# A change to a kernel

A Trainium2 kernel in raw Bass. Each change is traced through the code before it is run; then its result is given, and at the end why.

## The inputs

From the reference program:

~~~python
kernel_name = 'mk_adaln_d1_jaxref_r8_27b5dc'
~~~

The reference program's inputs, by name, type and shape:

~~~text
L0_attn_x: float32 [2, 2048, 256]
L0_attn_Wq: float32 [256, 256]
L0_attn_bq: float32 [256]
L0_attn_Wk: float32 [256, 256]
L0_attn_bk: float32 [256]
L0_attn_Wv: float32 [256, 256]
L0_attn_bv: float32 [256]
L0_attn_Wg: float32 [256, 256]
L0_attn_bg: float32 [256]
L0_attn_Wo: float32 [256, 256]
L0_attn_bo: float32 [256]
L0_ffn_W_up: float32 [1024, 256]
L0_ffn_W_gate: float32 [1024, 256]
L0_ffn_W_down: float32 [256, 1024]
L0_c: float32 [2, 256]
L0_wmod: float32 [256, 1536]
~~~

## The kernel

This version passes the check below. Parts that the changes do not touch are left out, as marked.

~~~python
import numpy as np
import concourse.bass as bass
from concourse import mybir
from contextlib import ExitStack
F32 = mybir.dt.float32
F16 = mybir.dt.float16
ALU = mybir.AluOpType
ACT = mybir.ActivationFunctionType
P = 128
B, T, D = 2, 2048, 256
H = 16
DK = D // H
CS = 64
E = 1024
DC = D // P
EC = E // P
TILES = 2
GT = TILES * P
CH = GT // CS
GROUPS = B * T // GT
FIRST = 5
ABS_CUTS = 2
WARM_UP = 12
PAIRS = EC // 2
QF = 64
QH = QF // DK
QUADS = D // QF
QW = QF + QH
LN_EPS = 1e-5
Q_EPS = 1e-8
DEN_EPS = 1e-6
S_N = 2.0 ** 5
S_W = 2.0 ** 10
S_O = 2.0 ** 4
S_H = 2.0 ** -7
S_QKVG = S_N * S_W
S_Y = S_O * S_W
# ... lines 38 to 51 left out
    return rope, mask, np.eye(P, dtype=np.float32)
def block_kernel(nc, x, w_attn, w_out, b_attn, b_out, w_up, w_gate, w_down, c_t, w_mod,
                 rope_t, mask_t, ident_t, batch_t, out):
    ctx = ExitStack()
    with ctx:
        def sb(name, shape, dt=F32):
            return ctx.enter_context(nc.sbuf_tensor(name, shape, dt))
        def sem(name):
            return ctx.enter_context(nc.semaphore(name))
# ... lines 61 to 71 left out
        bo_rows = sb("bo_rows", [P, D])
# ... lines 73 to 77 left out
        cb_scale = sb("cb_scale", [P, DC, B])
        sb_shift = sb("sb_shift", [P, DC, B])
        gates = sb("gates", [B, 2 * D])
        gate_sign = sb("gate_sign", [B, 2 * D])
        gate_abs = sb("gate_abs", [B, 2 * D])
        gb_scaled = sb("gb_scaled", [P, B, D])
        bo_scaled = sb("bo_scaled", [P, D])
        wa_hi = sb("wa_hi", [P, B, DC, 4 * D], F16)
        wa_lo = sb("wa_lo", [P, B, DC, 4 * D], F16)
        wo_hi = sb("wo_hi", [P, B, DC, D], F16)
        wo_lo = sb("wo_lo", [P, B, DC, D], F16)
        bias_a = sb("bias_a", [P, 4 * D], F16)
        bias_o = sb("bias_o", [P, D], F16)
        pick_a = sb("pick_a", [P, B, P], F16)
        pick_o = sb("pick_o", [P, B, P], F16)
        abs_sums = sb("abs_sums", [P, 3, ABS_CUTS])
        scale3 = sb("scale3", [P, 3])
        thr = sb("thr", [P, 2, 3])
        tanh_scale = sb("tanh_scale", [P, 1])
        prod3 = sb("prod3", [P, 2])
        ga_rows = sb("ga_rows", [P, B, D])
# ... lines 99 to 104 left out
        x_res = sb("x_res", [P, 2, TILES, D])
# ... lines 106 to 126 left out
        o_lo = sb("o_lo", [P, DC, GT], F16)
# ... lines 128 to 140 left out
        bank = [ctx.enter_context(nc.psum_tensor(f"bank{i}", [P, 512], F32)) for i in range(8)]
# ... lines 142 to 148 left out
        ps_y = bank[5][:, :].rearrange("p (s d) -> p s d", s=TILES)
# ... lines 150 to 157 left out
        xr_loaded = [sem(f"xr_loaded{i}") for i in range(2)]
# ... lines 159 to 161 left out
        mod_cols, gate_rows, shift_made, sa_made = sem("mod_cols"), sem("gate_rows"), sem("shift_made"), sem("sa_made")
        ca_made, second_made, gates_spread = sem("ca_made"), sem("second_made"), sem("gates_spread")
        gates_part, gates_made = sem("gates_part"), sem("gates_made")
        bias_sum, bias_hi, bias_lo = sem("bias_sum"), sem("bias_hi"), sem("bias_lo")
        wa_hi_made, wa_lo_made, wo_scl, wo_hi_made, wo_lo_made = [
            sem(n) for n in ("wa_hi_made", "wa_lo_made", "wo_scl", "wo_hi_made", "wo_lo_made")]
        bo_scl, bo_hi_made, bo_lo_made = sem("bo_scl"), sem("bo_hi_made"), sem("bo_lo_made")
        abs_made, abs_added, scale_sum, scale_made, thr_made = [
            sem(n) for n in ("abs_made", "abs_added", "scale_sum", "scale_made", "thr_made")]
        below_made, ternary_made, gb_made = sem("below_made"), sem("ternary_made"), sem("gb_made")
        const_made, ga_spread = sem("const_made"), sem("ga_spread")
        picks_zeroed, picks_made = sem("picks_zeroed"), sem("picks_made")
        ln_stats = [sem(f"ln{i}_stats") for i in (1, 2)]
# ... lines 175 to 195 left out
        LAST = GROUPS - 1
        def h2_parts(g):
            return (n1_hi, n1_lo) if g == LAST else (h2_hi, h2_lo)
# ... lines 199 to 201 left out
        def need(eng, semaphore, value):
            if not isinstance(value, int) or value > 0:
                eng.wait_ge(semaphore, value)
        def on(i, g):
            return not isinstance(i, int) or 0 <= g < GROUPS
        def upto(i, g):
            return 2 * i + g + 1 if not isinstance(i, int) else max(0, min(g + 1, GROUPS))
        def steps(eng, step):
            for t in range(-1, FIRST):
                step(0, t)
            with eng.Fori(0, (GROUPS - 1 - FIRST) // 2) as i:
                step(i, FIRST)
                step(i, FIRST + 1)
            step(0, GROUPS - 1)
            step(0, GROUPS)
        @block.sync
        def _(sp):
            def load_x(i, g):
                need(sp, ln_done[0], TILES * upto(i, g - 2))
                sp.dma_start(x_in[:, g % 2], x_v[g % 2, i + g // 2]).then_inc(x_loaded[g % 2], 16)
            def load_rope(i, g):
                need(sp, rope_multiplied, TILES * upto(i, g - 2))
                sp.dma_start(rope[:, g % 2], rope_t[i + g // 2].rearrange("p (s c) -> p s c", s=TILES))\
                  .then_inc(rope_loaded[g % 2], 16)
# ... lines 226 to 242 left out
            def step(i, k):
                if on(i, k + 1) and k >= 1:
                    load_x(i, k + 1)
                if on(i, k + 1) and k >= 0:
                    load_rope(i, k + 1)
                if on(i, k):
                    need(sp, x1_made, upto(i, k - 2))
                    sp.dma_start(x_res[:, k % 2], x_v[k % 2, i + k // 2]).then_inc(xr_loaded[k % 2], 16)
                if on(i, k - 3):
                    d = k - 3
                    sp.wait_ge(out_made, upto(i, d))
                    sp.dma_start(out_v[d % 2, i + d // 2], out_sb[:, d % 2]).then_inc(stored[d % 2], 16)
# ... lines 255 to 262 left out
        @block.gpsimd
        def _(pool):
            nc.gpsimd.memset(ones[:], 1.0).then_inc(const_made, 1)
            nc.gpsimd.memset(mean_mat[:], 1.0 / (D * E)).then_inc(const_made, 1)
            nc.gpsimd.memset(minus_half[:], -0.5).then_inc(const_made, 1)
            nc.gpsimd.memset(pick_a[:], 0.0).then_inc(picks_zeroed, 1)
            nc.gpsimd.memset(pick_o[:], 0.0).then_inc(picks_zeroed, 1)
            nc.gpsimd.memset(state[:, :, CH - 1], 0.0).then_inc(const_made, 1)
            nc.gpsimd.memset(v_ext[:, :, :, :, QF:QW], 1.0).then_inc(const_made, 1)
            pool.wait_ge(picks_zeroed, 2)
            pool.wait_ge(const_made, 5)
            n = 0
            for b in range(B):
                for pick, value, rows in ((pick_a, S_N, (32 * b, 64 + 32 * b)), (pick_o, 2 * S_O, (64 * b, 64 * b + 32))):
                    for row in rows:
                        need(pool, picks_made, n)
                        nc.gpsimd.memset(pick[row:row + 1, b, :], value).then_inc(picks_made, 1)
                        n += 1
            pool.wait_ge(picks_made, n)
            def inverse_std(i, g, which):
                pool.wait_ge(ln_var[which], upto(i, g))
                nc.gpsimd.tensor_tensor(rstd[:, which], var_s[:, which], minus_half[:], ALU.pow)\
                  .then_inc(ln_rstd[which], 1)
            def setup(place):
                if place == "output weights":
                    pool.wait_ge(s_wo, 32)
                    for b in range(B):
                        pool.wait_ge(ga_spread, b + 1)
                        nc.gpsimd.tensor_tensor(wo_scaled[b], wo32[:], ga_rows[:, b:b + 1].broadcast_to([P, DC, D]), ALU.mult)\
                          .then_inc(wo_scl, 1)
                if place == "output split":
                    for b in range(B):
                        pool.wait_ge(wo_hi_made, b + 1)
                        nc.gpsimd.tensor_tensor(wo_lo[:, b], wo_scaled[b], wo_hi[:, b], ALU.subtract).then_inc(wo_lo_made, 1)
            def step(i, k):
                nxt, pr, at, ff, dn = k + 1, k, k - 1, k - 2, k - 3
                def add_state(c):
                    pool.wait_ge(kv_masked, 2 * (upto(i, at) - 1) + min(c, 1) + 1)
                    if c > 0:
                        pool.wait_ge(state_made, CH * (upto(i, at) - 1) + c)
                    halves = slice(DC * (c // 2), DC * (c // 2 + 1))
                    nc.gpsimd.tensor_tensor(state[:, at % 2, c], state[:, at % 2, (c - 1) % CH], kv_m[:, c % 2, halves], ALU.add)\
                      .then_inc(state_made, 1)
                def add_rope(s):
                    pool.wait_ge(rope_multiplied, TILES * (upto(i, pr) - 1) + s + 1)
                    nc.gpsimd.tensor_tensor(rot[:, s], rot[:, s], neg[:, s], ALU.add).then_inc(rope_added, 1)
                def split_hidden(f, p):
                    pool.wait_ge(hid_hi_made, PAIRS * (upto(i, f) - 1) + p + 1)
                    nc.gpsimd.tensor_tensor(hid_lo[:, f % 2, 2 * p:2 * p + 2], hid[:, p],
                                            hid_hi[:, f % 2, 2 * p:2 * p + 2], ALU.subtract).then_inc(hid_lo_made, 1)
                def divide(u):
                    pool.wait_ge(num_gated, 2 * (upto(i, at) - 1) + u + 1)
                    by_quad = lambda t: t.rearrange("p s (h u e d) -> p (s h) u e d", h=DC, u=2, e=QH)[:, :, u]
                    inverse = rden[:].rearrange("p s (h u e) -> p (s h) u e", h=DC, u=2)[:, :, u]
                    nc.gpsimd.tensor_tensor(by_quad(o[:]), by_quad(gated[:]),
                                            inverse.unsqueeze(3).broadcast_to([P, TILES * DC, QH, DK]), ALU.mult)\
                      .then_inc(o_made, 1)
                def add_up(g):
                    pool.wait_ge(y2_gated, upto(i, g))
                    need(pool, stored[g % 2], 16 * (i + g // 2))
                    nc.gpsimd.tensor_tensor(out_sb[:, g % 2], y2g[:], x1[:, g % 2], ALU.add).then_inc(out_made, 1)
                if k == GROUPS:
                    inverse_std(i, ff, 1)
                    split_hidden(dn, PAIRS - 1)
                    add_state(0)
                    add_state(1)
                    add_state(2)
                    add_state(3)
                    divide(0)
                    divide(1)
                    add_up(dn)
                    split_hidden(ff, 0)
                    inverse_std(i, at, 1)
                    for p in range(1, PAIRS):
                        split_hidden(ff, p)
                    split_hidden(at, 0)
                    split_hidden(at, 1)
                    add_up(ff)
                    split_hidden(at, 2)
                    return
                if on(i, dn):
                    split_hidden(dn, PAIRS - 1)
                if on(i, ff):
                    inverse_std(i, ff, 1)
                if on(i, at):
                    add_state(0)
                if k == 0:
                    inverse_std(i, nxt, 0)
                if on(i, at):
                    add_state(1)
                if on(i, pr):
                    add_rope(0)
                if k == 1:
                    setup("output weights")
                if on(i, at):
                    add_state(2)
                    add_state(3)
                if on(i, pr):
                    add_rope(1)
                if k == 1:
                    setup("output split")
                if on(i, nxt) and k != 0:
                    inverse_std(i, nxt, 0)
                if on(i, dn):
                    add_up(dn)
                if on(i, at):
                    divide(0)
                    divide(1)
                if on(i, ff):
                    split_hidden(ff, 0)
                    split_hidden(ff, 1)
                    split_hidden(ff, 2)
            steps(pool, step)
        @block.scalar
        def _(act):
            act.wait_ge(s_c, 16)
            nc.scalar.activation(c_th[:], c_sb[:], ACT.Tanh, scale=0.5).then_inc(c_tanh, 1)
            def sum_abs(m, cuts=range(ABS_CUTS)):
                act.wait_ge(s_wf[m], 16)
                width = DC * E // ABS_CUTS
                for q in cuts:
                    need(act, abs_made, ABS_CUTS * m + q)
                    nc.scalar.activation(abs_junk[:, 0:width], wf32[:, m, width * q:width * (q + 1)], ACT.Abs,
                                         accum_out=abs_sums[:, m, q:q + 1]).then_inc(abs_made, 1)
            def setup(place):
                if place == "norm turned":
                    act.wait_ge(ca_made, 1)
                    act.wait_ge(s_wa, 16)
                    for c in range(DC):
                        nc.scalar.activation(wa_hi[:, 0, c], wa32[:, c], ACT.Copy, scale=ca_scale[:, c, 0:1])\
                          .then_inc(wa_hi_made, 1)
                    for half in range(2):
                        act.wait_ge(bias_sum, half + 1)
                        nc.scalar.activation(bias_a[:, 512 * half:512 * (half + 1)], bank[half][:], ACT.Copy, scale=S_W)\
                          .then_inc(bias_hi, 1)
                        nc.scalar.activation(wa_hi[:, 1, half], wa32[:, half], ACT.Copy, scale=ca_scale[:, half, 1:2])\
                          .then_inc(wa_hi_made, 1)
                    sum_abs(0)
                    sum_abs(1, (0,))
                if place == "first exp":
                    sum_abs(1, (1,))
                    sum_abs(2)
                if place == "output weights":
                    for b in range(B):
                        act.wait_ge(gates_spread, b + 1)
                        nc.scalar.activation(ga_rows[:, b], ps_gates[b][:, 0:D], ACT.Copy, scale=0.25 * S_W).then_inc(ga_spread, 1)
                if place == "output split":
                    for b in range(B):
                        act.wait_ge(wo_scl, b + 1)
                        nc.scalar.activation(wo_hi[:, b], wo_scaled[b], ACT.Copy).then_inc(wo_hi_made, 1)
                    act.wait_ge(bo_scl, 2)
                    nc.scalar.activation(bias_o[:], bo_scaled[:], ACT.Copy).then_inc(bo_hi_made, 1)
                if place == "down gates":
                    act.wait_ge(thr_made, 5)
                    for b in range(B):
                        nc.scalar.activation(gb_scaled[:, b], ps_gates[b][:, D:2 * D], ACT.Copy, scale=prod3[:, 1:2]).then_inc(gb_made, 1)
            def step(i, k):
                nxt, pr, at, ff, dn = k + 1, k, k - 1, k - 2, k - 3
                def keys_exp(s):
                    act.wait_ge(neg_made, TILES * (upto(i, pr) - 1) + s + 1)
                    nc.scalar.activation(neg[:, s], neg[:, s], ACT.Exp).then_inc(exp_made, 1)
                def values_and_gate(s):
                    n = TILES * (upto(i, pr) - 1) + s + 1
                    act.wait_ge(vg_projected, n)
                    nc.scalar.activation(v_ext[:, pr % 2, s, :, 0:QF],
                                         ps_vg[:, 0:D].rearrange("p (h v) -> p h v", v=QF), ACT.Copy,
                                         scale=S_O / S_QKVG).then_inc(v_copied, 1)
                    nc.scalar.activation(gate_t[:, pr % 2, s], ps_vg[:, D:2 * D], ACT.Tanh,
                                         scale=0.5 / S_QKVG).then_inc(gate_made, 1)
                def tanh_up(f, p):
                    n = PAIRS * (upto(i, f) - 1) + p + 1
                    act.wait_ge(up_made, n)
                    need(act, hid_lo_made, n - PAIRS)
                    nc.scalar.activation(hid[:, p], ps_up[p % 2], ACT.Tanh, scale=tanh_scale[:, 0:1])\
                      .then_inc(tanh_made, 1)
                def hidden_high(f, p):
                    act.wait_ge(hid_made, PAIRS * (upto(i, f) - 1) + p + 1)
                    nc.scalar.activation(hid_hi[:, f % 2, 2 * p:2 * p + 2], hid[:, p], ACT.Copy)\
                      .then_inc(hid_hi_made, 1)
                def modulate(g):
                    act.wait_ge(n2_turned, upto(i, g))
                    for c in range(DC):
                        nc.scalar.activation(h2[:, c], ps_tr[:, c], ACT.Identity,
                                             scale=cb_scale[:, c, g % 2:g % 2 + 1],
                                             bias=sb_shift[:, c, g % 2:g % 2 + 1]).then_inc(h2_made, 1)
                    act.wait_ge(h2_made, DC * upto(i, g))
                    nc.scalar.activation(h2_parts(g)[0][:], h2[:], ACT.Copy).then_inc(h2_hi_made, 1)
                def output_high():
                    act.wait_ge(o_turned, upto(i, at))
                    nc.scalar.activation(o_hi[:], ps_tr, ACT.Copy).then_inc(o_hi_made, 1)
# ... lines 453 to 521 left out
        def _(dve):
            dve.wait_ge(c_tanh, 1)
            nc.vector.scalar_tensor_tensor(silu_c[:], c_th[:], 1.0, c_sb[:], ALU.add, ALU.mult).then_inc(silu_made, 1)
            def weights_low(b, c):
                dve.wait_ge(wa_hi_made, DC * b + c + 1)
                nc.vector.scalar_tensor_tensor(wa_lo[:, b, c], wa32[:, c], ca_scale[:, c, b:b + 1], wa_hi[:, b, c],
                                               ALU.mult, ALU.subtract).then_inc(wa_lo_made, 1)
            def less(m):
                dve.wait_ge(thr_made, 4)
                need(dve, ternary_made, 2 * (m - 1))
                nc.vector.tensor_scalar(below[m % 2], wf32[:, m], thr[:, 1, m:m + 1], None, ALU.is_lt).then_inc(below_made, 1)
            def ternary(m, half):
                dve.wait_ge(below_made, m + 1)
                cols = slice(DC * E // 2 * half, DC * E // 2 * (half + 1))
                nc.vector.scalar_tensor_tensor(w3[:, m, cols], wf32[:, m, cols], thr[:, 0, m:m + 1], below[m % 2][:, cols],
                                               ALU.is_gt, ALU.subtract).then_inc(ternary_made, 1)
            def setup(place):
# ... lines 539 to 559 left out
                if place == "gate rows":
                    dve.wait_ge(gate_rows, 1)
                    nc.vector.tensor_scalar(gate_sign[:], bank[3][0:B, :], 0.0, 2.0, ALU.is_ge, ALU.mult).then_inc(gates_part, 1)
                    dve.wait_ge(gates_part, 1)
                    nc.vector.scalar_tensor_tensor(gate_abs[:], gate_sign[:], 1.0, bank[3][0:B, :], ALU.subtract, ALU.mult)\
                      .then_inc(gates_part, 1)
                if place == "gate rows sign":
                    dve.wait_ge(gates_part, 2)
                    nc.vector.tensor_scalar(gate_sign[:], gate_sign[:], 1.0, None, ALU.subtract).then_inc(gates_part, 1)
                    dve.wait_ge(gates_part, 3)
                    nc.vector.scalar_tensor_tensor(gates[:], gate_abs[:], 0.5, gate_sign[:], ALU.max, ALU.mult).then_inc(gates_made, 1)
                if place == "second columns":
                    dve.wait_ge(mod_cols, 2)
                    nc.vector.tensor_scalar(cb_scale[:], ps_mod[:, :, :, 3], 0.5, 1.0, ALU.mult, ALU.add).then_inc(second_made, 1)
                    nc.vector.tensor_scalar(sb_shift[:], ps_mod[:, :, :, 2], 0.5 * S_N, None, ALU.mult).then_inc(second_made, 1)
                if place == "output bias":
                    dve.wait_ge(ga_spread, B)
                    dve.wait_ge(s_wo, 32)
                    for b in range(B):
                        r = slice(64 * b, 64 * b + 64)
                        nc.vector.tensor_tensor(bo_scaled[r], bo_rows[r], ga_rows[r, b], ALU.mult).then_inc(bo_scl, 1)
                if place == "output bias low":
                    dve.wait_ge(bo_hi_made, 1)
                    for b in range(B):
                        r = slice(64 * b + 32, 64 * b + 64)
                        nc.vector.tensor_tensor(bias_o[r], bo_scaled[r], bias_o[r], ALU.subtract).then_inc(bo_lo_made, 1)
                if place == "sums":
                    dve.wait_ge(abs_made, 3 * ABS_CUTS)
                    nc.vector.tensor_reduce(scale3[:], abs_sums[:], axis=mybir.AxisListType.X, op=ALU.add).then_inc(abs_added, 1)
                    dve.wait_ge(s_mask, 16)
                if place == "scales":
                    dve.wait_ge(scale_sum, 1)
                    nc.vector.tensor_scalar(scale3[:], bank[0][:, 0:3], Q_EPS, None, ALU.add).then_inc(scale_made, 1)
                    dve.wait_ge(scale_made, 1)
                    nc.vector.tensor_scalar(thr[:, 0], scale3[:], 0.5, None, ALU.mult).then_inc(thr_made, 1)
                    nc.vector.tensor_scalar(thr[:, 1], scale3[:], -0.5, None, ALU.mult).then_inc(thr_made, 1)
                    nc.vector.tensor_scalar(tanh_scale[:], scale3[:, 0:1], 0.5 / S_N, None, ALU.mult).then_inc(thr_made, 1)
                    nc.vector.tensor_tensor(prod3[:, 0:1], scale3[:, 0:1], scale3[:, 1:2], ALU.mult).then_inc(thr_made, 1)
                    dve.wait_ge(thr_made, 4)
                    nc.vector.scalar_tensor_tensor(prod3[:, 1:2], prod3[:, 0:1], 0.25 / S_H, scale3[:, 2:3],
                                                   ALU.mult, ALU.mult).then_inc(thr_made, 1)
            def tile_stats(i, g, which, src):
                for s in range(TILES):
                    nc.vector.bn_stats(stats[:, which, s], src[:, s]).then_inc(ln_stats[which], 1)
            def mean_var(i, g, which):
                for s in range(TILES):
                    nc.vector.bn_aggr(mv[:, which, s], stats[:, which, s]).then_inc(ln_mv[which], 1)
                dve.wait_ge(ln_mv[which], TILES * upto(i, g))
                nc.vector.tensor_scalar(var_s[:, which], mv[:, which, :, 1], LN_EPS, S_N ** -2, ALU.add, ALU.mult)\
                  .then_inc(ln_var[which], 1)
            def normalise(i, g, which, src, dst):
                dve.wait_ge(ln_rstd[which], upto(i, g))
                for s in range(TILES):
                    nc.vector.tensor_scalar(dst[:, s], src[:, s], mv[:, which, s, 0:1], rstd[:, which, s:s + 1],
                                            ALU.subtract, ALU.mult).then_inc(ln_done[which], 1)
            def step(i, k):
                nxt, pr, at, ff, dn = k + 1, k, k - 1, k - 2, k - 3
                def mask_state(c):
                    dve.wait_ge(kv_summed, upto(i, at))
                    nc.vector.tensor_tensor(kv_m[:, c], ps_kv[c], mask[:], ALU.mult).then_inc(kv_masked, 1)
                def rotate(s):
                    dve.wait_ge(qk_projected, TILES * (upto(i, pr) - 1) + s + 1)
                    if s == 0:
                        dve.wait_ge(rope_loaded[pr % 2], 16 * (i + pr // 2 + 1))
                    heads = ps_qk[:, :].rearrange("p (h f) -> p h f", f=DK)
                    pairs = ps_qk[:, :].rearrange("p (h f u) -> p h f u", f=DK // 2, u=2)
                    nc.vector.tensor_tensor(rot[:, s].rearrange("p (h f) -> p h f", f=DK), heads,
                                            rope[:, pr % 2, s, 0:DK].unsqueeze(1).broadcast_to([P, 2 * H, DK]), ALU.mult)
                    nc.vector.tensor_tensor(neg[:, s].rearrange("p (h f u) -> p h f u", f=DK // 2, u=2), pairs[:, :, :, ::-1],
                                            rope[:, pr % 2, s, DK:2 * DK].rearrange("p (f u) -> p f u", u=2).unsqueeze(1)
                                            .broadcast_to([P, 2 * H, DK // 2, 2]), ALU.mult).then_inc(rope_multiplied, 1)
                def negative(s):
                    n = TILES * (upto(i, pr) - 1) + s + 1
                    dve.wait_ge(rope_added, n)
                    nc.vector.tensor_scalar(neg[:, s], rot[:, s], 0.0, None, ALU.min).then_inc(neg_made, 1)
                def elu_one(s):
                    n = TILES * (upto(i, pr) - 1) + s + 1
                    dve.wait_ge(exp_made, n)
                    nc.vector.scalar_tensor_tensor(qk[:, pr % 2, s], rot[:, s], 0.0, neg[:, s], ALU.max, ALU.add)\
                      .then_inc(qk_made, 1)
                def silu_gate(f, p):
                    n = PAIRS * (upto(i, f) - 1) + p + 1
                    dve.wait_ge(gate_up_made, n)
                    dve.wait_ge(tanh_made, n)
                    nc.vector.scalar_tensor_tensor(hid[:, p], hid[:, p], 1.0, ps_gate[p % 2], ALU.add, ALU.mult)\
                      .then_inc(hid_part, 1)
                    dve.wait_ge(hid_part, n)
                    nc.vector.scalar_tensor_tensor(hid[:, p], hid[:, p], S_H / S_N ** 2, ps_up[p % 2], ALU.mult, ALU.mult)\
                      .then_inc(hid_made, 1)
                def gate_num(u):
                    n = 2 * (upto(i, at) - 1) + u + 1
                    by_quad = lambda t: t.rearrange("p s (h u e) -> p (s h) u e", h=DC, u=2)[:, :, u]
                    dve.wait_ge(num_made, upto(i, at))
                    nc.vector.tensor_scalar(by_quad(den[:]), ps_num[u][:, :, QF:QW], DEN_EPS, None, ALU.add).then_inc(den_made, 1)
                    nc.vector.scalar_tensor_tensor(by_quad(gated[:]), by_quad(gate_t[:, at % 2]), 1.0,
                                                   ps_num[u][:, :, 0:QF], ALU.add, ALU.mult)
                    dve.wait_ge(den_made, n)
                    nc.vector.reciprocal(by_quad(rden[:]), by_quad(den[:])).then_inc(num_gated, 1)
                def modulated_low(g):
                    dve.wait_ge(h2_hi_made, upto(i, g))
                    hi, lo = h2_parts(g)
                    nc.vector.tensor_tensor(lo[:], h2[:], hi[:], ALU.subtract).then_inc(h2_lo_made, 1)
                def gate_down(g):
                    dve.wait_ge(y2_made, upto(i, g))
                    need(dve, out_made, upto(i, g) - 1)
                    nc.vector.tensor_tensor(y2g[:], ps_y2, gb_scaled[:, g % 2:g % 2 + 1].broadcast_to([P, TILES, D]),
                                            ALU.mult).then_inc(y2_gated, 1)
                def output_low():
                    dve.wait_ge(o_hi_made, upto(i, at))
                    nc.vector.tensor_tensor(o_lo[:], ps_tr, o_hi[:], ALU.subtract).then_inc(o_lo_made, 1)
                def residual():
                    dve.wait_ge(y_made, upto(i, at))
                    dve.wait_ge(xr_loaded[at % 2], 16 * (i + at // 2 + 1))
                    need(dve, out_made, upto(i, at) - 2)
                    nc.vector.scalar_tensor_tensor(x1[:, at % 2], ps_y, 1.0 / S_Y, x_res[:, at % 2], ALU.mult, ALU.add)\
                      .then_inc(x1_made, 1)
                    dve.wait_ge(x1_made, upto(i, at))
                    nc.vector.bn_stats(stats[:, 1, 0], x1[:, at % 2, 0]).then_inc(ln_stats[1], 1)
                if k == GROUPS:
# ... lines 679 to 746 left out
                if on(i, nxt) and k != 0:
                    dve.wait_ge(x_loaded[nxt % 2], 16 * (i + nxt // 2 + 1))
                    tile_stats(i, nxt, 0, x_in[:, nxt % 2])
                    dve.wait_ge(ln_stats[0], TILES * upto(i, nxt))
                if on(i, ff):
                    modulated_low(ff)
                if on(i, nxt) and k != 0:
                    mean_var(i, nxt, 0)
                if on(i, pr) and k != 0:
                    elu_one(0)
                if k == 0:
                    setup("gate rows sign")
                    setup("sums")
                if on(i, dn):
                    gate_down(dn)
                if on(i, at):
                    gate_num(0)
                if on(i, pr):
                    negative(1)
                if on(i, at):
# ... lines 767 to 769 left out
                if on(i, nxt) and k != 0:
                    normalise(i, nxt, 0, x_in[:, nxt % 2], n1)
                if on(i, ff):
                    silu_gate(ff, 0)
                if on(i, pr):
                    elu_one(1)
                if k == 1:
                    setup("output bias low")
                if on(i, ff):
                    silu_gate(ff, 1)
                if on(i, at):
                    output_low()
                if k == 1:
                    ternary(0, 1)
                    ternary(1, 0)
                if k == 2:
                    ternary(2, 0)
                    ternary(2, 1)
                if on(i, ff):
                    silu_gate(ff, 2)
                if on(i, at):
                    residual()
                if on(i, nxt):
                    dve.wait_ge(n1_hi_made, upto(i, nxt))
                    nc.vector.tensor_tensor(n1_lo[:], ps_tr, n1_hi[:], ALU.subtract).then_inc(n1_lo_made, 1)
                if on(i, at):
                    nc.vector.bn_stats(stats[:, 1, 1], x1[:, at % 2, 1]).then_inc(ln_stats[1], 1)
# ... lines 797 to 800 left out
                    dve.wait_ge(ln_stats[0], 2 * TILES)
                    mean_var(i, 1, 0)
                    setup("bias")
                    normalise(i, 1, 0, x_in[:, 1], n1)
                if k == 0:
                    setup("scales")
                    setup("second columns")
                    less(0)
                    setup("output bias")
            steps(dve, step)
        @block.tensor
        def _(pe):
            def mod_columns(kinds):
                for c in range(DC):
                    for n, which in kinds:
                        for kk in range(DC):
                            col = which * D + c * P
                            last = nc.tensor.matmul(ps_mod[:, c, :, n], wmod[:, kk, col:col + P], silu_c[:, kk],
                                                    start=kk == 0, stop=kk == DC - 1)
                last.then_inc(mod_cols, 1)
            def setup(place):
                if place == "norm made":
                    pe.wait_ge(s_wmod_a, 16)
                    pe.wait_ge(silu_made, 1)
                    mod_columns(((0, 0), (1, 1)))
                if place == "norm turned":
                    pe.wait_ge(sa_made, B)
                    pe.wait_ge(s_wa, 16)
                    pe.wait_ge(s_ba, 16)
                    pe.wait_ge(const_made, 5)
                    for half in range(2):
                        cols = slice(512 * half, 512 * (half + 1))
                        for c in range(DC):
                            nc.tensor.matmul(bank[half][:], sa_rows[:, c].rearrange("p a b n -> p (a b n)"),
                                             wa32[:, c, cols], start=c == 0, stop=False)
                        nc.tensor.matmul(bank[half][:], ones[:], ba[:, cols], start=False, stop=True).then_inc(bias_sum, 1)
                    pe.wait_ge(picks_made, 4 * B)
                if place == "first projected":
                    pe.wait_ge(s_wmod_b, 16)
                    for kk in range(DC):
                        rhs = wmod[:, kk].rearrange("p (n d) -> p n d", n=6)[:, 2::3, :]
                        last = nc.tensor.matmul(bank[3][0:B, :].rearrange("p (n d) -> p n d", n=2), silu_c[:, kk], rhs,
                                                start=kk == 0, stop=kk == DC - 1)
                    last.then_inc(gate_rows, 1)
                if place == "second columns":
                    pe.wait_ge(shift_made, 1)
                    mod_columns(((2, 3), (3, 4)))
                if place == "gates":
                    pe.wait_ge(gates_made, 1)
                    pe.wait_ge(s_batch, 16)
                    for b in range(B):
                        nc.tensor.matmul(ps_gates[b][:], batch_rows[:, b], gates[:], start=True, stop=True).then_inc(gates_spread, 1)
                if place == "mean":
                    pe.wait_ge(abs_added, 1)
                    nc.tensor.matmul(bank[0][:, 0:3], mean_mat[:], scale3[:], start=True, stop=True).then_inc(scale_sum, 1)
                if place == "before output":
                    pe.wait_ge(wo_lo_made, B)
                    pe.wait_ge(bo_lo_made, 2)
                if place == "before up":
                    pe.wait_ge(ternary_made, 4)
                    pe.wait_ge(gb_made, B)
                if place == "before down":
                    pe.wait_ge(ternary_made, 6)
            def keep_busy(products, free=bank[0]):
                for _ in range(products):
                    nc.tensor.matmul(free[:, 0:P], mean_mat[:], mean_mat[:], start=True, stop=True)
            pe.wait_ge(const_made, 2)
            keep_busy(WARM_UP)
            def turn(src):
                for s in range(TILES):
                    for c in range(DC):
                        last = nc.tensor.transpose(ps_tr[:, c, s * P:(s + 1) * P], src[:, s, c * P:(c + 1) * P], ident[:])
                return last
            def step(i, k):
                nxt, pr, at, ff, dn = k + 1, k, k - 1, k - 2, k - 3
                def project(s, cols, dst, b, sig, first):
                    toks = slice(s * P, (s + 1) * P)
                    if first:
                        pe.wait_ge(wa_lo_made, DC * (b + 1))
                    for c in range(DC):
                        nc.tensor.matmul(dst[:], n1_hi[:, c, toks], wa_hi[:, b, c, cols], start=c == 0, stop=False)
                        nc.tensor.matmul(dst[:], n1_hi[:, c, toks], wa_lo[:, b, c, cols], start=False, stop=False)
                        nc.tensor.matmul(dst[:], n1_lo[:, c, toks], wa_hi[:, b, c, cols], start=False, stop=False)
                    if first:
                        pe.wait_ge(bias_lo, 2)
                    nc.tensor.matmul(dst[:], pick_a[:, b], bias_a[:, cols], start=False, stop=True).then_inc(sig, 1)
                def project_qk(s):
                    if s == 0:
                        need(pe, x1_made, upto(i, pr - 2))
                        pe.wait_ge(n1_lo_made, upto(i, pr))
                    else:
                        pe.wait_ge(rope_multiplied, TILES * (upto(i, pr) - 1) + 1)
                    project(s, slice(0, 2 * D), ps_qk, pr % 2, qk_projected, s == 0 and k in (0, 1))
                def project_vg(s):
                    if s == 0:
                        if k < 3:
                            need(pe, gate_made, TILES * upto(i, pr - 1))
                        else:
                            need(pe, y2_gated, upto(i, dn))
                    else:
                        pe.wait_ge(gate_made, TILES * (upto(i, pr) - 1) + 1)
                    project(s, slice(2 * D, 4 * D), ps_vg, pr % 2, vg_projected, False)
                def kv_waits(g):
                    need(pe, num_gated, 2 * upto(i, g - 1) - 1)
                    need(pe, hid_made, PAIRS * upto(i, g - 2) - 1)
                    if g == 0:
                        pe.wait_ge(second_made, 2)
                    pe.wait_ge(v_copied, TILES * upto(i, g))
                    pe.wait_ge(qk_made, TILES * upto(i, g))
                def numerator_waits():
                    pe.wait_ge(q_copied, upto(i, at))
                    pe.wait_ge(kv_masked, TILES * (upto(i, at) - 1) + 1)
                    need(pe, hid_made, PAIRS * upto(i, at - 2))
                    if k == 1:
                        pe.wait_ge(gb_made, B)
                    pe.wait_ge(state_made, CH * upto(i, at))
                def sum_kv():
                    for s in range(TILES):
                        for h in range(DC):
                            for u in range(2):
                                for c in range(2):
                                    r = slice(CS * c, CS * (c + 1))
                                    f = slice(D + h * P + u * QF, D + h * P + (u + 1) * QF)
                                    last = nc.tensor.matmul(ps_kv[c][QF * u:QF * (u + 1), DC * s + h], qk[r, at % 2, s, f],
                                                            v_ext[r, at % 2, s, 2 * h + u], start=True, stop=True)
                    last.then_inc(kv_summed, 1)
                def numerator():
                    for s in range(TILES):
                        for h in range(DC):
                            for u in range(2):
                                f = slice(QF * u, QF * (u + 1))
                                for c in range(2):
                                    toks = slice((2 * s + c) * CS, (2 * s + c + 1) * CS)
                                    last = nc.tensor.matmul(ps_num[u][CS * c:CS * (c + 1), DC * s + h], q_t[f, h, toks],
                                                            state[f, at % 2, 2 * s + c, h], start=True, stop=True)
                    last.then_inc(num_made, 1)
# ... lines 937 to 969 left out
                def down_pair(g, p):
# ... lines 971 to 974 left out
                    for s in range(TILES):
# ... lines 976 to 982 left out
                        if g == LAST and p == PAIRS - 1:
                            last.then_inc(last_y2_made, 1)
                    return last
                def turn_norm(g):
                    pe.wait_ge(ln_done[1], TILES * upto(i, g))
                    turn(n2).then_inc(n2_turned, 1)
                def turn_output():
                    pe.wait_ge(o_made, TILES * upto(i, at))
                    need(pe, h2_made, DC * upto(i, ff))
                    turn(o).then_inc(o_turned, 1)
                def project_output():
                    pe.wait_ge(o_lo_made, upto(i, at))
                    need(pe, rope_multiplied, TILES * upto(i, pr))
                    for s in range(TILES):
                        toks = slice(s * P, (s + 1) * P)
                        for c in range(DC):
                            nc.tensor.matmul(ps_y[:, s], o_hi[:, c, toks], wo_hi[:, at % 2, c], start=c == 0, stop=False)
                            nc.tensor.matmul(ps_y[:, s], o_hi[:, c, toks], wo_lo[:, at % 2, c], start=False, stop=False)
                            nc.tensor.matmul(ps_y[:, s], o_lo[:, c, toks], wo_hi[:, at % 2, c], start=False, stop=False)
                        last = nc.tensor.matmul(ps_y[:, s], pick_o[:, at % 2], bias_o[:], start=False, stop=True)
                    last.then_inc(y_made, 1)
                if k == GROUPS:
                    sum_kv()
                    turn(qk[:, at % 2]).then_inc(q_turned, 1)
                    pe.wait_ge(q_copied, upto(i, at))
                    turn_norm(ff)
# ... lines 1009 to 1100 left out
def kernel(**inputs):
# ... lines 1102 to 1123 left out
    args = [nc.dram_tensor(f"in_{k}", v.shape, F32, kind="ExternalInput").ap() for k, v in arrays.items()]
    out = nc.dram_tensor("block_out", (B, T, D), F32, kind="ExternalOutput").ap()
# ... lines 1126 to 1129 left out
~~~

## The check

Each version is built for the chip and then run in the instruction-level simulator with its race detector on. The run must end, and the outputs must be finite and agree with the reference within bounds. A version can fail by a data race, a semaphore race, a deadlock, NaN or inf, wrong values, a read of memory that it has not written, or a refusal by the build. The simulator fills memory that was never written with NaN and refuses most reads of bytes that still belong to an earlier tile.

## Change 1, to the kernel above

~~~diff
--- before.py
+++ after.py
@@ -81,15 +81,13 @@
         gate_sign = sb("gate_sign", [B, 2 * D])
         gate_abs = sb("gate_abs", [B, 2 * D])
         gb_scaled = sb("gb_scaled", [P, B, D])
-        bo_scaled = sb("bo_scaled", [P, D])
+        bo_gated = sb("bo_gated", [P, B, D])
         wa_hi = sb("wa_hi", [P, B, DC, 4 * D], F16)
         wa_lo = sb("wa_lo", [P, B, DC, 4 * D], F16)
         wo_hi = sb("wo_hi", [P, B, DC, D], F16)
         wo_lo = sb("wo_lo", [P, B, DC, D], F16)
         bias_a = sb("bias_a", [P, 4 * D], F16)
-        bias_o = sb("bias_o", [P, D], F16)
         pick_a = sb("pick_a", [P, B, P], F16)
-        pick_o = sb("pick_o", [P, B, P], F16)
         abs_sums = sb("abs_sums", [P, 3, ABS_CUTS])
         scale3 = sb("scale3", [P, 3])
         thr = sb("thr", [P, 2, 3])
@@ -165,7 +163,7 @@
         bias_sum, bias_hi, bias_lo = sem("bias_sum"), sem("bias_hi"), sem("bias_lo")
         wa_hi_made, wa_lo_made, wo_scl, wo_hi_made, wo_lo_made = [
             sem(n) for n in ("wa_hi_made", "wa_lo_made", "wo_scl", "wo_hi_made", "wo_lo_made")]
-        bo_scl, bo_hi_made, bo_lo_made = sem("bo_scl"), sem("bo_hi_made"), sem("bo_lo_made")
+        bo_gated_made, residual_biased = sem("bo_gated_made"), sem("residual_biased")
         abs_made, abs_added, scale_sum, scale_made, thr_made = [
             sem(n) for n in ("abs_made", "abs_added", "scale_sum", "scale_made", "thr_made")]
         below_made, ternary_made, gb_made = sem("below_made"), sem("ternary_made"), sem("gb_made")
@@ -266,18 +264,16 @@
             nc.gpsimd.memset(mean_mat[:], 1.0 / (D * E)).then_inc(const_made, 1)
             nc.gpsimd.memset(minus_half[:], -0.5).then_inc(const_made, 1)
             nc.gpsimd.memset(pick_a[:], 0.0).then_inc(picks_zeroed, 1)
-            nc.gpsimd.memset(pick_o[:], 0.0).then_inc(picks_zeroed, 1)
             nc.gpsimd.memset(state[:, :, CH - 1], 0.0).then_inc(const_made, 1)
             nc.gpsimd.memset(v_ext[:, :, :, :, QF:QW], 1.0).then_inc(const_made, 1)
-            pool.wait_ge(picks_zeroed, 2)
+            pool.wait_ge(picks_zeroed, 1)
             pool.wait_ge(const_made, 5)
             n = 0
             for b in range(B):
-                for pick, value, rows in ((pick_a, S_N, (32 * b, 64 + 32 * b)), (pick_o, 2 * S_O, (64 * b, 64 * b + 32))):
-                    for row in rows:
-                        need(pool, picks_made, n)
-                        nc.gpsimd.memset(pick[row:row + 1, b, :], value).then_inc(picks_made, 1)
-                        n += 1
+                for row in (32 * b, 64 + 32 * b):
+                    need(pool, picks_made, n)
+                    nc.gpsimd.memset(pick_a[row:row + 1, b, :], S_N).then_inc(picks_made, 1)
+                    n += 1
             pool.wait_ge(picks_made, n)
             def inverse_std(i, g, which):
                 pool.wait_ge(ln_var[which], upto(i, g))
@@ -317,6 +313,13 @@
                     nc.gpsimd.tensor_tensor(by_quad(o[:]), by_quad(gated[:]),
                                             inverse.unsqueeze(3).broadcast_to([P, TILES * DC, QH, DK]), ALU.mult)\
                       .then_inc(o_made, 1)
+                def bias_residual():
+                    if k == 1:
+                        pool.wait_ge(bo_gated_made, 1)
+                    pool.wait_ge(xr_loaded[at % 2], 16 * (i + at // 2 + 1))
+                    nc.gpsimd.tensor_tensor(x_res[:, at % 2], x_res[:, at % 2],
+                                            bo_gated[:, at % 2:at % 2 + 1].broadcast_to([P, TILES, D]), ALU.add)\
+                      .then_inc(residual_biased, 1)
                 def add_up(g):
                     pool.wait_ge(y2_gated, upto(i, g))
                     need(pool, stored[g % 2], 16 * (i + g // 2))
@@ -330,6 +333,7 @@
                     add_state(3)
                     divide(0)
                     divide(1)
+                    bias_residual()
                     add_up(dn)
                     split_hidden(ff, 0)
                     inverse_std(i, at, 1)
@@ -344,14 +348,14 @@
                     split_hidden(dn, PAIRS - 1)
                 if on(i, ff):
                     inverse_std(i, ff, 1)
+                if on(i, pr):
+                    add_rope(0)
                 if on(i, at):
                     add_state(0)
                 if k == 0:
                     inverse_std(i, nxt, 0)
                 if on(i, at):
                     add_state(1)
-                if on(i, pr):
-                    add_rope(0)
                 if k == 1:
                     setup("output weights")
                 if on(i, at):
@@ -359,8 +363,6 @@
                     add_state(3)
                 if on(i, pr):
                     add_rope(1)
-                if k == 1:
-                    setup("output split")
                 if on(i, nxt) and k != 0:
                     inverse_std(i, nxt, 0)
                 if on(i, dn):
@@ -368,6 +370,10 @@
                 if on(i, at):
                     divide(0)
                     divide(1)
+                if k == 1:
+                    setup("output split")
+                if on(i, at):
+                    bias_residual()
                 if on(i, ff):
                     split_hidden(ff, 0)
                     split_hidden(ff, 1)
@@ -410,8 +416,6 @@
                     for b in range(B):
                         act.wait_ge(wo_scl, b + 1)
                         nc.scalar.activation(wo_hi[:, b], wo_scaled[b], ACT.Copy).then_inc(wo_hi_made, 1)
-                    act.wait_ge(bo_scl, 2)
-                    nc.scalar.activation(bias_o[:], bo_scaled[:], ACT.Copy).then_inc(bo_hi_made, 1)
                 if place == "down gates":
                     act.wait_ge(thr_made, 5)
                     for b in range(B):
@@ -575,14 +579,8 @@
                 if place == "output bias":
                     dve.wait_ge(ga_spread, B)
                     dve.wait_ge(s_wo, 32)
-                    for b in range(B):
-                        r = slice(64 * b, 64 * b + 64)
-                        nc.vector.tensor_tensor(bo_scaled[r], bo_rows[r], ga_rows[r, b], ALU.mult).then_inc(bo_scl, 1)
-                if place == "output bias low":
-                    dve.wait_ge(bo_hi_made, 1)
-                    for b in range(B):
-                        r = slice(64 * b + 32, 64 * b + 64)
-                        nc.vector.tensor_tensor(bias_o[r], bo_scaled[r], bias_o[r], ALU.subtract).then_inc(bo_lo_made, 1)
+                    nc.vector.scalar_tensor_tensor(bo_gated[:], bo_rows[:].unsqueeze(1).broadcast_to([P, B, D]), 2.0 / S_W,
+                                                   ga_rows[:], ALU.mult, ALU.mult).then_inc(bo_gated_made, 1)
                 if place == "sums":
                     dve.wait_ge(abs_made, 3 * ABS_CUTS)
                     nc.vector.tensor_reduce(scale3[:], abs_sums[:], axis=mybir.AxisListType.X, op=ALU.add).then_inc(abs_added, 1)
@@ -669,7 +667,7 @@
                     nc.vector.tensor_tensor(o_lo[:], ps_tr, o_hi[:], ALU.subtract).then_inc(o_lo_made, 1)
                 def residual():
                     dve.wait_ge(y_made, upto(i, at))
-                    dve.wait_ge(xr_loaded[at % 2], 16 * (i + at // 2 + 1))
+                    dve.wait_ge(residual_biased, upto(i, at))
                     need(dve, out_made, upto(i, at) - 2)
                     nc.vector.scalar_tensor_tensor(x1[:, at % 2], ps_y, 1.0 / S_Y, x_res[:, at % 2], ALU.mult, ALU.add)\
                       .then_inc(x1_made, 1)
@@ -757,6 +755,7 @@
                 if k == 0:
                     setup("gate rows sign")
                     setup("sums")
+                    setup("second columns")
                 if on(i, dn):
                     gate_down(dn)
                 if on(i, at):
@@ -773,8 +772,6 @@
                     silu_gate(ff, 0)
                 if on(i, pr):
                     elu_one(1)
-                if k == 1:
-                    setup("output bias low")
                 if on(i, ff):
                     silu_gate(ff, 1)
                 if on(i, at):
@@ -804,7 +801,6 @@
                     normalise(i, 1, 0, x_in[:, 1], n1)
                 if k == 0:
                     setup("scales")
-                    setup("second columns")
                     less(0)
                     setup("output bias")
             steps(dve, step)
@@ -834,7 +830,7 @@
                             nc.tensor.matmul(bank[half][:], sa_rows[:, c].rearrange("p a b n -> p (a b n)"),
                                              wa32[:, c, cols], start=c == 0, stop=False)
                         nc.tensor.matmul(bank[half][:], ones[:], ba[:, cols], start=False, stop=True).then_inc(bias_sum, 1)
-                    pe.wait_ge(picks_made, 4 * B)
+                    pe.wait_ge(picks_made, 2 * B)
                 if place == "first projected":
                     pe.wait_ge(s_wmod_b, 16)
                     for kk in range(DC):
@@ -855,7 +851,6 @@
                     nc.tensor.matmul(bank[0][:, 0:3], mean_mat[:], scale3[:], start=True, stop=True).then_inc(scale_sum, 1)
                 if place == "before output":
                     pe.wait_ge(wo_lo_made, B)
-                    pe.wait_ge(bo_lo_made, 2)
                 if place == "before up":
                     pe.wait_ge(ternary_made, 4)
                     pe.wait_ge(gb_made, B)
@@ -998,8 +993,8 @@
                         for c in range(DC):
                             nc.tensor.matmul(ps_y[:, s], o_hi[:, c, toks], wo_hi[:, at % 2, c], start=c == 0, stop=False)
                             nc.tensor.matmul(ps_y[:, s], o_hi[:, c, toks], wo_lo[:, at % 2, c], start=False, stop=False)
-                            nc.tensor.matmul(ps_y[:, s], o_lo[:, c, toks], wo_hi[:, at % 2, c], start=False, stop=False)
-                        last = nc.tensor.matmul(ps_y[:, s], pick_o[:, at % 2], bias_o[:], start=False, stop=True)
+                            last = nc.tensor.matmul(ps_y[:, s], o_lo[:, c, toks], wo_hi[:, at % 2, c],
+                                                    start=False, stop=c == DC - 1)
                     last.then_inc(y_made, 1)
                 if k == GROUPS:
                     sum_kv()
~~~

### Trace

1. Hunks in order.
 - Buffers: `bo_scaled`, `bias_o`, `pick_o` go; `bo_gated` [P, B, D] F32 arrives.
 - Semaphores: three `bo_*` go; `bo_gated_made`, `residual_biased` arrive.
 - Pool start: no `pick_o` memset, `picks_zeroed` waits 1, four `pick_a` row memsets.
 - Pool: new `bias_residual()`, in-place on `x_res[:, at % 2]`, called at `k == GROUPS` and in ordinary steps.
 - Pool step: `add_rope(0)` moves above `add_state(0)` and above the `k == 0` call of `inverse_std(i, nxt, 0)`; "output split" moves below `divide`.
 - ACT: the `bias_o` copy and its `bo_scl` wait go.
 - DVE: "output bias" becomes one `scalar_tensor_tensor`; "output bias low" goes; `residual` waits on `residual_biased`; "second columns" moves up inside step 0.
 - PE: `picks_made` waits 2*B; the `bo_lo_made` wait goes; the bias matmul goes and `stop` moves to `c == DC - 1`.

2. Space. Each partition gains B*D*4 = 2048 bytes and loses 1024 (`bo_scaled`) + 512 (`bias_o`) + 512 (`pick_o`, 2*128*2). The net is zero.

3. Counts at the start of Pool. `picks_zeroed` gets one increment and is waited at 1. `const_made` still gets five. The row loop makes 2 rows for each of 2 batches, so `picks_made` reaches 4 and PE waits 2*B = 4. These agree.

4. Scaling of the bias. Formerly a pick of 2*S_O met bias rows high plus low, together bo*ga_rows with ga_rows = 0.25*S_W*gate. After 1/S_Y that is 2*0.25*gate*bo = 0.5*gate*bo. Now 2.0/S_W * bo * 0.25*S_W*gate is also 0.5*gate*bo, added to x before `x1`. The value is unchanged, and all operands of the new instruction are in SBUF on VectorE. The Pool addition is SBUF only too, as the Trainium skill's GPSIMD page requires.

5. Who writes `bo_gated` and `ga_rows` first? `dve.wait_ge(ga_spread, B)` and `dve.wait_ge(s_wo, 32)` precede the DVE write. Pool's `if k == 1: pool.wait_ge(bo_gated_made, 1)` precedes the first read, and later trips follow it in the Pool stream.

6. `x_res` ordering. SP loads group k after `need(sp, x1_made, upto(i, k - 2))`. Pool waits `xr_loaded[at % 2]` at 16*(i + at//2 + 1): 16 for at = 0, and 48 + 16i for at = 4. It then increments `residual_biased`. DVE waits that at `upto(i, at)`: 1 for at = 0, 2i + 5 for at = 4, 16 for at = 15. The reload of a half is behind `x1_made`, which is behind the Pool write. No access to `x_res` is left unordered.

7. PSUM group of `ps_y`. Each s begins with `start=c == 0` and ends at c = 1 with `stop`; `last` is that final matmul, carrying `y_made`. Per the Trainium skill's TensorE page, matmuls complete in program order, so the signal covers both halves.

8. Does moving `add_rope(0)` ahead of `add_state(0)` close a cycle for k >= 1? Formerly `add_rope(0)` already stood before `add_state(2)` and `add_state(3)`, and the printed consumer of state in PE is `pe.wait_ge(state_made, CH * upto(i, at))`, needing all four. So `rotate(0)` cannot depend on that numerator wait if the passing order ends. No printed wait makes it depend on states 0 and 1 alone.

9. Step k = 0 on Pool is different. There `at` = -1 is off, so the old order was `inverse_std(i, 1, 0)` then `add_rope(0)`. The new order is `add_rope(0)`, then `inverse_std(i, 1, 0)`. The first now waits `rope_multiplied` >= 2*(1 - 1) + 0 + 1 = 1 before the second can issue.
 What has `ln_rstd[0]` reached then? At k = -1, nxt = 0, `if on(i, nxt) and k != 0: inverse_std(i, nxt, 0)` ran once, giving 1.

10. Who waits for the second increment? DVE's `normalise(i, 1, 0, x_in[:, 1], n1)` begins with `dve.wait_ge(ln_rstd[which], upto(i, g))`, so `ln_rstd[0]` >= 2. Its enclosing condition lies in the omitted lines 797 to 800. Can the printed lines place it?
 The block stands at the end of `step`, after
 `dve.wait_ge(n1_hi_made, upto(i, nxt))`, and the general `normalise` of nxt is excluded at k = 0 by `k != 0`. At k = 0 that wait is for `n1_hi_made` >= 2, the high part of group 1's normalised rows. Were the block in step 0, DVE would wait for group 1's result before normalising group 1, and the passing kernel would hang. So the block runs at the end of step -1. The separate `if k == 0:` just below it, and the literal 1 in place of `nxt`, agree with that.

11. Where is the first `rotate(0)`? Its count uses pr = k, and `upto(i, pr) - 1` starts at zero for k = 0, so it belongs to DVE step 0, after the whole of step -1. Its body waits `qk_projected` and then increments `rope_multiplied`. No other printed line increments `rope_multiplied`.

12. The two streams side by side:
 - DVE: step -1 `mean_var(1)`, "bias", `normalise(1)` blocked on `ln_rstd[0]` >= 2; only afterwards step 0 `rotate(0)`.
 - Pool: step 0 `add_rope(0)` blocked on `rope_multiplied` >= 1; only afterwards `inverse_std(1, 0)`, the sole source of `ln_rstd[0]` = 2.
 Each waits for what stands behind the other's wait. In-order queues on both engines leave no way round it. In the old order `inverse_std(1, 0)` needed only `ln_var[0]` >= 2, supplied by `mean_var(1)` before DVE's wait, so it went through.

13. Remaining places. "Output split" below `divide`: it feeds `wo_lo_made`, waited only in "before output", while `divide` needs `num_gated`, from the numerator, ahead of the output projection. Whether an omitted ordering in PE matters cannot be seen. "Second columns" before `less(0)` in DVE step 0 needs `mod_cols` 2, from PE after `shift_made`; its placement in PE is omitted. At `k == GROUPS`, `bias_residual` waits only on a load whose gate is `x1_made` 14, already met.

14. Weighing. The rewritten bias arithmetic, the `x_res` handover and the counts hold. The reordering at k = 0 forms a cycle between Pool and DVE independent of timing, and it is met in the first group, before any output. The main inference is the place of `normalise(1)`, which the `n1_hi_made` wait forces. The forecast is a deadlock: DVE held on `ln_rstd[0]`, Pool held on `rope_multiplied`.

Verdict before the run: it deadlocks (chance of passing: 4 in 100).

### Result

The version deadlocked.

~~~text
DeadlockException: Deadlock detected!
simulate(): machine quiescent with 50 timeline(s) still parked — deadlock:
  core 0 I-1049: parked on SemWait { wait: SyncWait { sync_type: semaphore, id: 159, ant_name: Some("ln1_rstd"), wait_mode: sem_ge_imm, wait_value: Some(2), wait_reg: None }, receive_overhead_ns: 7 }
  core 0 I-1890: parked on SemWait { wait: SyncWait { sync_type: semaphore, id: 168, ant_name: Some("rope_multiplied"), wait_mode: sem_ge_imm, wait_value: Some(1), wait_reg: None }, receive_overhead_ns: 29 }
~~~

## Trying a fix

Steps 9 to 12 found it. Of 50 parked timelines the message prints two: I-1049 on `ln1_rstd` 2 is `normalise(i, 1, 0, x_in[:, 1], n1)`, and I-1890 on `rope_multiplied` 1 is `add_rope(0)`. Only step 0's `inverse_std` must go first again; `add_rope(0)` can stay above `add_state(0)`.

~~~diff
--- before.py
+++ after.py
@@ -349,10 +349,10 @@
                 if on(i, ff):
                     inverse_std(i, ff, 1)
-                if on(i, pr):
-                    add_rope(0)
-                if on(i, at):
-                    add_state(0)
                 if k == 0:
                     inverse_std(i, nxt, 0)
+                if on(i, pr):
+                    add_rope(0)
+                if on(i, at):
+                    add_state(0)
                 if on(i, at):
                     add_state(1)
~~~

In step 0 Pool now waits first for `ln_var[0]` 2, which `mean_var(i, 1, 0)` supplies before DVE blocks, so both streams advance. No count or buffer changes. The risk is a second fault hidden so far: `setup("second columns")` waits `mod_cols` 2 earlier in DVE step 0, and its PE place is left out; so is PE's order around `add_state(0)`. The printed waits close no cycle there, so passing is likely. Chance of passing: 87 in 100.

The patched version passed the check.

The run confirms that the cycle is gone and that no second fault stops the check; the patched version was not run on a chip. The patch cures the fault. It gives up only `add_rope(0)` ahead of `inverse_std(i, nxt, 0)` at k = 0 and keeps it above `add_state(0)`. "I-1890 on `rope_multiplied` 1 is `add_rope(0)`" is not certain: PE's `project_qk(1)` waits for the same value at k = 0.

## Why change 1 failed

The deciding rule comes from the code, plus the Trainium skill's PSUM page, which states that the VectorE and GpSimdE queues are strict FIFO: an instruction cannot pass a wait ahead of it on its own queue. Before the change, `inverse_std(i, nxt, 0)` stood first in Pool's step 0 and needed only a count that `mean_var(i, 1, 0)` supplies ahead of DVE's own wait. A chip would hang too (not run).

The trace in hindsight. The forecast was right by the real cause. Steps 9 to 12 decided it and hold. The recounts hold: net space 2048 - 1024 - 512 - 512 = 0, four picks, the 0.5 bias factor, `residual_biased` up to 16. Step 10 rested on left-out lines, placing `normalise` of group 1 in step -1; its argument from `n1_hi_made` was sound, and the message supports it. The doubts of step 8 and of step 13, on `add_rope(0)` ahead of `add_state(0)`, "output split" and "second columns", are settled for the simulator by the patched version, which keeps those orders.

To carry over. When instructions on one in-order queue are reordered, trace the prologue step separately: check that a moved wait's producer does not stand behind a wait that an instruction now queued after it must satisfy.
